# A change to a kernel

A Trainium2 kernel in raw Bass. Each change is traced through the code before it is run; then its result is given, and at the end why.

## The inputs

From the reference program:

~~~python
kernel_name = 'mk_early_fusion_d1_tok_img768_r4_2a2ab4'
~~~

The reference program's inputs, by name, type and shape:

~~~text
x: float32 [32, 3, 96, 96]
txt: float32 [32, 128, 192]
L0_tok_ln1_g: float32 [768]
L0_tok_ln1_b: float32 [768]
L0_tok_W_lin: float32 [768, 192]
L0_tok_b_lin: float32 [192]
L0_tok_ln2_g: float32 [192]
L0_tok_ln2_b: float32 [192]
L0_tok_pos_embedding: float32 [1, 37, 192]
L0_tok_cls_token: float32 [1, 1, 192]
L0_attn_Wq: float32 [192, 192]
L0_attn_bq: float32 [192]
L0_attn_Wk: float32 [192, 192]
L0_attn_bk: float32 [192]
L0_attn_Wv: float32 [192, 192]
L0_attn_bv: float32 [192]
L0_ffn_ln1_g: float32 [192]
L0_ffn_ln1_b: float32 [192]
L0_ffn_in_w: float32 [576, 192]
L0_ffn_in_b: float32 [576]
L0_ffn_out_w: float32 [192, 192]
L0_ffn_out_b: float32 [192]
L0_ffn_mlp_w1: float32 [192, 768]
L0_ffn_mlp_b1: float32 [768]
L0_ffn_mlp_w2: float32 [768, 192]
L0_ffn_mlp_b2: float32 [192]
L0_ffn_ln2_g: float32 [192]
L0_ffn_ln2_b: float32 [192]
L0_ffn_gate_w: float32 [4, 192]
L0_ffn_gate_b: float32 [4]
L0_ffn_exp_w1: float32 [4, 192, 768]
L0_ffn_exp_b1: float32 [4, 768]
L0_ffn_exp_w2: float32 [4, 768, 192]
L0_ffn_exp_b2: float32 [4, 192]
~~~

## The kernel

This version passes the check below. Parts that the changes do not touch are left out, as marked.

~~~python
from contextlib import ExitStack
import numpy as np
import concourse.bass as bass
from concourse import mybir
F32 = mybir.dt.float32
F32R = mybir.dt.float32r
ALU = mybir.AluOpType
ACT = mybir.ActivationFunctionType
AX_X = mybir.AxisListType.X
I32 = mybir.dt.int32
P = 128
B = 32
NPATCH = 36
NIMG = NPATCH + 1
NTXT = 128
S = NIMG + NTXT
SE = S + S % 2
D = 192
# ... lines 19 to 21 left out
NH = 12
HD = D // NH
# ... lines 24 to 27 left out
KH = HID // P
KD = (128, 64)
# ... lines 30 to 33 left out
GT = TB * TG
GROUPS = B * S // GT
# ... lines 36 to 40 left out
RBUF = 3
# ... lines 42 to 48 left out
REGION = ROWS
LIST_ROWS = NE * REGION + GT
BLOCKS = LIST_ROWS // GT
# ... lines 52 to 59 stand in the diff
    return TG if i < FULL else TG // 2
def rows_of(i):
    return TB * parts_of(i)
# ... lines 63 to 65 left out
    return sum(parts_of(j) for j in range(i % 2, i + 1, 2))
# ... lines 67 to 69 left out
HEAD_IN = [2 * (2 * r + half) + c if c < 2 else 8 + 2 * r + half for c in range(3) for half in range(2) for r in range(2)]
V_COLS = [h * HD + e for h in HEAD_IN for e in range(HD)]
SETUP_COLS = (("lnp_g", (KP,)), ("lnp_b", (KP,)), ("fg", (2,)), ("fb", (2,)), ("ln2_b", (D,)), ("wqa", (2, DA)), ("wka", (2, DA)),
              ("wqk", (2, 4, P)), ("wv", (2, D)))
CONST_COLS = (("wlin", (KP, D)), ("lin_bias", (D,)), ("g2", (D,)), ("pos0", (D,)), ("vb", (D,)), ("wva", (2, D)),
# ... lines 75 to 81 stand in the diff
def width(cols):
    return sum(int(np.prod(shape)) for _, shape in cols)
class Steps:
    def __init__(self, sem, eng):
        self.sem, self.eng, self.base, self.k = sem, eng, 0, 0
    def at(self, base):
        self.base, self.k = base, 0
    def link(self, ins):
        self.k += 1
        ins.then_inc(self.sem, 1)
        self.eng.wait_ge(self.sem, self.base + self.k)
# ... lines 93 to 95 left out
def build_program(nc, a, out):
    ctx = ExitStack()
    def sem(name):
        return ctx.enter_context(nc.semaphore(name))
    def sb(stack, name, shape, dt=F32):
        return stack.enter_context(nc.sbuf_tensor(name, shape, dt))
# ... lines 102 to 104 left out
    listd = nc.dram_tensor("expert_rows", [LIST_ROWS, RC], F32, kind="Internal").ap()
    w1d = nc.dram_tensor("expert_w1_parts", [NE, P, 4 * HID], F32, kind="Internal").ap()
    PS = ctx.enter_context(nc.psum_tensor("PS", [P, 8, 512], F32))
# ... lines 108 to 117 left out
    one = ExitStack()
# ... lines 119 to 141 left out
    head_at = sb(one, "head_at", [P, 4], mybir.dt.int32)
    own = sb(one, "own", [P, 4])
# ... lines 144 to 152 stand in the diff
    CN = sb(one, "CN", [P, 3, D])
    CNT = sb(one, "CNT", [P, 2, 3 * P])
# ... lines 155 to 159 left out
    nb = sb(one, "nb", [P, 6, 6])
# ... lines 161 to 168 left out
    for tensor, cols in ((setup_consts, SETUP_COLS), (consts, CONST_COLS)):
        at = 0
        for name, shape in cols:
# ... lines 172 to 174 left out
    wlin = runs["wlin"].rearrange("p (k d) -> p k d", k=KP)
    wqk = runs["wqk"].rearrange("p (k m e) -> p k m e", k=2, m=4)
# ... lines 177 to 183 stand in the diff
    XPB = sb(one, "XPB", [P, 2, PD])
    XNTB = sb(one, "XNTB", [P, KP, P])
    TK = sb(one, "TK", [P, 1 + PTILES, D])
    pmv = sb(one, "pmv", [P, PTILES, 2])
    pneg = sb(one, "pneg", [P, PTILES])
    pve = sb(one, "pve", [P, PTILES])
# ... lines 190 to 197 left out
    XNTS = (XNT, XNTB)
# ... lines 199 to 270 left out
    X = sb(two, "X", [TB, XBUF, TG, D])
# ... lines 272 to 276 left out
    R = (R0, R1, R2)
# ... lines 278 to 302 left out
    yvar_ready = sem("yvar_ready")
# ... lines 304 to 312 left out
    pool_step = sem("pool_step")
# ... lines 314 to 340 left out
    v_ps = sem("v_ps")
    v_ready = sem("v_ready")
# ... lines 343 to 351 stand in the diff
    ctx_ps = sem("ctx_ps")
    ctx_ready = sem("ctx_ready")
# ... lines 354 to 356 left out
    x1_ready = sem("x1_ready")
# ... lines 358 to 400 left out
    def qk_bank(m):
        return (2, 7, 6, 3)[m]
    def patch_bank(t):
# ... lines 404 to 419 stand in the diff
    def prefix_bank(n):
        return 4 if n < GROUPS - 2 else 7
# ... lines 422 to 428 left out
    def _(sp):
# ... lines 430 to 435 left out
        def load_tokens(i):
            for b in range(2):
                sp.dma_start(H[64 * b + 1:64 * b + NIMG, 2, :], tokd[bass.ds((2 * i + b) * NPATCH, NPATCH), :]).then_inc(txt_in, 16)
        def first_tokens():
            for b in range(2):
                sp.dma_start(H[64 * b + 1:64 * b + NIMG, 2, :], TK[NPATCH * b:NPATCH * b + NPATCH, 1, :]).then_inc(txt_in, 16)
# ... lines 442 to 455 left out
        sp.dma_start(TK[:, 2:1 + PTILES, :], a["pos_rows"][:, 2:1 + PTILES, :]).then_inc(pos_in[1], 16)
# ... lines 457 to 462 left out
        def store_tile(i, src, dst, done):
            sp.dma_start(dst[bass.ds(2 * i, 2), NIMG:S, :].rearrange("b p d -> p b d"), src[:, 0:2, :]).then_inc(done, 16)
            for b in range(2):
                sp.dma_start(dst[bass.ds(2 * i + b, 1), 0:NIMG, :].rearrange("o n d -> (o n) d"),
                             src[64 * b:64 * b + NIMG, 2, :]).then_inc(done, 16)
# ... lines 468 to 473 left out
        def x1_store(i):
            sp.wait_ge(x1_ready, i + 1)
# ... lines 476 to 481 left out
        def vec(dst, src):
            sp.dma_start(dst, src).then_inc(vec_in, 16)
# ... lines 484 to 509 left out
        def fill(n):
            for k in range(FILL):
                to = listd[bass.ds(n * FILL * GT + k * GT, GT), :].rearrange("(a p) c -> p a c", p=TB)
# ... lines 513 to 524 left out
        def rows(t, n):
# ... lines 526 to 582 left out
    def _(pool):
# ... lines 584 to 586 left out
        def yrstd(t):
            pool.wait_ge(yvar_ready, t + 1)
            nc.gpsimd.tensor_tensor(yrs[:, t:t + 1], yve[:, t:t + 1], eps_half[:, 0:1], ALU.pow).then_inc(ypow_ready, 1)
            pool.wait_ge(ypow_ready, t + 1)
            nc.gpsimd.tensor_tensor(ynb[:, t:t + 1], yneg[:, t:t + 1], yrs[:, t:t + 1], ALU.mult).then_inc(yrstd_ready, 1)
        def patch_tokens(t):
            pool.wait_ge(ynorm_ready, t)
            y = YN[:, t % 3, :]
            nc.gpsimd.tensor_tensor(y, y, g2, ALU.mult).then_inc(yscaled_ready, 1)
# ... lines 596 to 606 left out
        pool.wait_ge(ident_ready, 1)
        nc.gpsimd.affine_select(out=ident[:, :], in_=ident[:, :], compare_op=ALU.not_equal, fill=1.0, base=0,
# ... lines 609 to 627 stand in the diff
        pool.wait_ge(empty_ready, 1)
        nc.gpsimd.iota(empty[:, :, D + NE].bitcast(I32), [[TB, TG]], base=ROWS, channel_multiplier=1).then_inc(empty_ready, 1)
        nc.gpsimd.iota(token_id[:, :, :], [[GT, GROUPS], [TB, TG]], base=0, channel_multiplier=1).then_inc(empty_ready, 1)
# ... lines 631 to 634 left out
        def residual(i, first=False):
            pool.wait_ge(u_ready, i + 1)
            if not first:
                pool.wait_ge(x1_ready, i)
# ... lines 639 to 641 left out
        def body(i, lin=True, first=False):
# ... lines 643 to 646 left out
            residual(i, first)
            if lin:
                rstd(i + 1, 5)
# ... lines 650 to 655 stand in the diff
        prstd(2)
        positions(1)
# ... lines 658 to 690 left out
        body(0, first=True)
# ... lines 692 to 694 left out
        pool.wait_ge(x1_ready, PAIRS)
        nc.gpsimd.memset(euler[:, :, :], float(np.e)).then_inc(phase_done, 1)
        nc.gpsimd.memset(tri[:, :, :], 1.0).then_inc(pool_step, 1)
        pool.wait_ge(pool_step, 6)
        nc.gpsimd.affine_select(out=tri[:, :, :], in_=tri[:, :, :], compare_op=ALU.is_gt, fill=0.0, base=0,
                                pattern=[[1, LISTS], [-1, LISTS]], channel_multiplier=0).then_inc(pool_step, 1)
        nc.gpsimd.memset(earlier_f[:, :], 1.0).then_inc(pool_step, 1)
        pool.wait_ge(pool_step, 8)
        nc.gpsimd.affine_select(out=earlier_f[:, :], in_=earlier_f[:, :], compare_op=ALU.is_gt, fill=0.0, base=0,
                                pattern=[[1, TB]], channel_multiplier=-1).then_inc(pool_step, 1)
        pool.wait_ge(pool_step, 9)
        nc.gpsimd.memset(ZF[64:P, 1, :], 0.0).then_inc(pool_step, 1)
        pool.wait_ge(pool_step, 10)
# ... lines 708 to 719 left out
        nc.gpsimd.iota(plan[:, 1, :], [[GT, TILES]], base=0, channel_multiplier=0).then_inc(pool_step, 1)
# ... lines 721 to 778 left out
    def _(act):
        def copy(dst, src, scale=1.0):
            return nc.scalar.activation(dst, src, ACT.Copy, scale=scale)
        def scores_of_tokens():
            act.wait_ge(setup_ps, 2)
            copy(AT[:, 0, :], PS[:, 0, 0:DA], float(D) ** -0.5)
            copy(AT[0:65, 1, :], PS[0:65, 0, DA:2 * DA], float(D) ** -0.5).then_inc(setup_act, 1)
        def value_bias_T():
            act.wait_ge(setup_ps, 4)
            copy(vbT[:, 0, :], PS[:, 0, 0:P])
            copy(vbT[:, 1, :], PS[:, 0, P:2 * P]).then_inc(setup_act, 1)
        def transposed(dst, bank, rows, ready):
# ... lines 791 to 809 stand in the diff
            copy(fb_rep[:, 0, :], fb[:, 0:1].to_broadcast([P, P]))
            copy(fb_rep[0:64, 1, :], fb[0:64, 1:2].to_broadcast([64, P])).then_inc(bias_rows_ready, 1)
        def patch_weights(ks):
            act.wait_ge(setup_first_in, 16)
            act.wait_ge(const_first_in, 16)
            for k in ks:
# ... lines 816 to 823 left out
        def centred(t):
            act.wait_ge(mean_ready, t + 1)
            x = XPS[t % PBUF]
            nc.scalar.activation(x[:, :], x[:, :], ACT.Identity, bias=pneg[:, t:t + 1], scale=1.0).then_inc(xn_ready, 1)
        def ynormed(t):
# ... lines 829 to 831 left out
            nc.scalar.activation(YN[:, t % 3, :], YR[:, t % 3, :], ACT.Identity, bias=ynb[:, t:t + 1],
                                 scale=yrs[:, t:t + 1]).then_inc(ynorm_ready, 1)
        def xnT(t):
# ... lines 835 to 837 left out
            to, bank = XNTS[t % 2], patch_bank(t)
            copy(to[:, 0:4, :], PS[:, bank, :].rearrange("p (k c) -> p k c", k=4))
            copy(to[:, 4:6, :], PS[:, bank + 1, 0:2 * P].rearrange("p (k c) -> p k c", k=2)).then_inc(xnT_ready, 1)
        def xaT(j):
            act.wait_ge(xaT_ps, j + 1)
            transposed(XAT, 6, 65, xaT_ready)
        def lin_y(j, m):
            act.wait_ge(lin_y_ps, j * 2 + m + 1)
            copy(YB[0:KA[m], m, :, :], PS[0:KA[m], 6 + m, 0:2 * S].rearrange("p (b q) -> p b q", b=2)).then_inc(lin_y_ready, 1)
        def lin_v(j):
            act.wait_ge(lin_v_ps, j + 1)
            copy(VL[:, 0:2, :], PS[:, 6, 0:2 * D].rearrange("p (b d) -> p b d", b=2))
            copy(VL[:, 2, :], PS[:, 7, 0:D]).then_inc(lin_v_ready, 1)
        def lin_m(j):
            act.wait_ge(lin_m_ps, j * 2 + 1)
            copy(MT[:, :, 0:S], PS[:, 6, 0:2 * S].rearrange("p (b q) -> p b q", b=2))
            act.wait_ge(lin_m_ps, j * 2 + 2)
            for b in range(2):
                own = slice(64 * b, 64 * b + NIMG)
                last = copy(MI[own, b, 0:S], PS[own, 7, 0:S])
            last.then_inc(lin_m_ready, 1)
        def zT(j):
            act.wait_ge(zT_ps, j + 1)
            copy(ZH[:, :], PS[:, 6, 0:2 * D])
            copy(ZS[0:64, :], PS[0:64, 7, 0:2 * D]).then_inc(zT_high, 1)
        def queries(j):
            for v, m in enumerate((0, 0, 2)):
                act.wait_ge(qk_ps, j * 4 + QK_ORDER.index(m) + 1)
                to = Q[:, v, :].rearrange("p (b q) -> p b q", b=2)[:, :, 0:S]
                nc.scalar.activation(to, PS[:, qk_bank(m), 0:2 * SE].rearrange("p (b q) -> p b q", b=2)[:, :, 0:S], ACT.Identity,
# ... lines 868 to 874 stand in the diff
            if f == 1:
                act.wait_ge(h1_ready, PAIRS)
            if f == 0:
                act.wait_ge(v_ready, PAIRS)
                act.wait_ge(ub_ready, PAIRS)
            act.wait_ge(raw_in[f], 64)
            for k in range(2):
                last = copy(w1_parts(f)[:, 2 * k, :], rw1[:, f, k, :])
            last.then_inc(w1hi_ready, 1)
# ... lines 884 to 933 stand in the diff
        centred(0)
        patch_weights(range(4, KP))
# ... lines 936 to 974 left out
        def token_high(n, at):
            act.wait_ge(actT_ps, n + 1)
            copy(XH[:, at, :], PS[:, 0, 0:GT])
            copy(XS[0:64, at, :], PS[0:64, 1, 0:GT]).then_inc(actT_hi, 1)
        token_high(0, 0)
        act.wait_ge(x1_ready, PAIRS)
        nc.scalar.activation(ones[:, :], ident[:, 0:TB], ACT.Copy, scale=0.0, bias=1.0).then_inc(phase_done, 1)
# ... lines 982 to 984 left out
        def scaled(k, to, n=GT):
# ... lines 986 to 999 left out
        def gelu(base, m, bias, n=GT):
            act.wait_ge(up_ps, base + m + 1)
            act.wait_ge(hid_ready, base + m + 1)
            nc.scalar.activation(GF[:, m % 3, 0:n], PS[:, 2 + m % 2, 0:n], ACT.Gelu, bias=bias, scale=1.0).then_inc(gelu_ready, 1)
        def mlp_gelus(n, ms):
            for m in ms:
                gelu(n * KH, m, b1c[:, 0, m:m + 1])
                act.wait_ge(gelu_ready, n * KH + m + 1 + 2)
                copy(GH[0][:, m, :], GF[:, m % 3, :]).then_inc(high_ready, 1)
# ... lines 1009 to 1023 left out
        def turn(i):
            base = (GROUPS + i + 1) * KH
# ... lines 1026 to 1030 left out
            for m in range(KH):
                gelu(base, m, b1c[:, bass.ds(e + 1, 1), m:m + 1].rearrange("p a b -> p (a b)"), rows_of(i + 1))
                if m % 2 == 0:
                    n = rows_of(i + 1)
                    act.wait_ge(gelu_ready, base + m + 1 + 2)
                    copy(GH[(i + 1) % 2][:, m, 0:n], GF[:, m % 3, 0:n]).then_inc(high_ready, 1)
# ... lines 1037 to 1042 left out
        def row_high_out(i):
# ... lines 1044 to 1047 left out
            for t in range(parts_of(i)):
                act.wait_ge(down_ps, GROUPS * TG + parts_to(i) + t + 1)
                nc.scalar.activation(YO[:, at, t, :], PS[0:TB, 4 + t, 0:D], ACT.Copy, scale=cs[:, i, t:t + 1]).then_inc(high_out, 1)
# ... lines 1051 to 1054 left out
    def _(dve):
        steps = Steps(dve_step, dve)
        tt, ts, cp = nc.vector.tensor_tensor, nc.vector.tensor_scalar, nc.vector.tensor_copy
        stt = nc.vector.scalar_tensor_tensor
        def own_masks():
# ... lines 1060 to 1065 stand in the diff
            for k in ks:
                last = ts(wpatch[:, k, :], wlin[:, k, :], lnp_g[:, k:k + 1], None, ALU.mult)
            last.then_inc(wpatch_ready, 1)
# ... lines 1069 to 1076 left out
        def pair_biases():
            dve.wait_ge(setup_ps, 3)
            dve.wait_ge(const_in, 16)
            steps.link(tt(qkb[:, :], qkb[:, :], PS[:, 1, 2 * D:2 * D + 4], ALU.add))
# ... lines 1081 to 1086 stand in the diff
            dve.wait_ge(high_weights_ready, 1)
            for k in range(2):
                for to, w in ((wqkr, wqk[:, k, :, :]), (wvr, wv[:, k, :])):
                    last = stt(to[:, 2 * k + 1], w, fg[:, k:k + 1], to[:, 2 * k].bitcast(F32), ALU.mult, ALU.subtract)
# ... lines 1091 to 1094 left out
        def stats(j, k, src, n):
# ... lines 1096 to 1101 left out
            ts(ve[:, k - 1, 0:n], mv[:, k - 1, 0:n, 1], EPS, None, ALU.add).then_inc(var_ready[k], 1)
# ... lines 1103 to 1107 left out
        def patch_stats(t):
# ... lines 1109 to 1113 left out
            ts(pneg[:, t:t + 1], pmv[:, t, 0:1], -1.0, None, ALU.mult).then_inc(mean_ready, 1)
            ts(pve[:, t:t + 1], pmv[:, t, 1:2], EPS, None, ALU.add).then_inc(pvar_ready, 1)
        def token_stats(t):
# ... lines 1117 to 1125 left out
            ts(yve[:, t:t + 1], ymv[:, t, 1:2], EPS, None, ALU.add).then_inc(yvar_ready, 1)
        def first_patch_tokens():
# ... lines 1128 to 1130 left out
            stt(TK[:, 1, :], Y2[:, :], yrs[:, 0:1], TK[:, 1, :], ALU.mult, ALU.add).then_inc(token_ready, 1)
        def tokens(j):
            dve.wait_ge(txt_in, j * 48 + 48)
            stats(j, 3, lambda t: H[:, t, :], 3)
        def lin_in(j):
            normed(j, 3, lambda t: H[:, t, :], lambda t: XA[:, t, 0:D], 3).then_inc(xa_ready, 1)
        def lin_out(j):
# ... lines 1138 to 1140 left out
            for b in range(2):
                rows = slice(64 * b, 64 * b + 64)
# ... lines 1143 to 1151 left out
            ts(ve[:, 4, :], mv[:, 3, :, 1], 1.0 + EPS, EPS * EPS, ALU.mult, ALU.add).then_inc(var_ready[5], 1)
            ts(ve[:, 3, :], mv[:, 3, :, 1], EPS, None, ALU.add).then_inc(var_ready[4], 1)
# ... lines 1154 to 1157 left out
        def z_low(j):
            dve.wait_ge(zT_high, j + 1)
            tt(ZL[:, :], PS[:, 6, 0:2 * D], ZH[:, :].bitcast(F32), ALU.subtract)
            tt(ZS[64:P, :], PS[0:64, 7, 0:2 * D], ZS[0:64, :].bitcast(F32), ALU.subtract).then_inc(zT_ready, 1)
        def z_out(j):
            dve.wait_ge(rstd_ready[5], j + 1)
            for t in range(3):
                last = ts(Z[:, t, :], H1[:, t, :], mv[:, 3, t, 0:1], rs[:, 4, t:t + 1], ALU.subtract, ALU.mult)
            last.then_inc(z_ready, 1)
# ... lines 1167 to 1194 stand in the diff
            dve.wait_ge(ctx_ps, i * 3 + t + 1)
            src = PS[:, 3 + t, 0:NH * 32].rearrange("p (h e) -> p h e", h=NH)
            steps.link(nc.vector.reciprocal(rec[:, t, :], src[:, :, HD]))
            tt(CN[:, t, :].rearrange("p (h e) -> p h e", h=NH), src[:, :, 0:HD],
               rec[:, t, :].unsqueeze(2).to_broadcast([P, NH, HD]), ALU.mult).then_inc(ctx_ready, 1)
        def normedT(i):
            dve.wait_ge(cnT_ps, i + 1)
            cp(CNT[:, 0, :], PS[:, 0, 0:3 * P])
            cp(CNT[:, 1, :], PS[:, 1, 0:3 * P]).then_inc(cnT_ready, 1)
        def x1_out(i):
# ... lines 1205 to 1208 left out
            tt(X1[:, 2, :], PS[:, 5, 0:D], UB[:, 2, :], ALU.add).then_inc(x1_ready, 1)
        def w1_low(f):
            dve.wait_ge(w1hi_ready, W1_ORDER.index(f) + 1)
            for k in range(2):
                last = tt(w1_parts(f)[:, 2 * k + 1, :], rw1[:, f, k, :], w1_parts(f)[:, 2 * k, :].bitcast(F32), ALU.subtract)
            last.then_inc(w1lo_ready, 1)
        def w2_low(f):
            dve.wait_ge(w2hi_ready, f + 1)
# ... lines 1217 to 1250 stand in the diff
        def last_body(i):
            maxima(i, 0)
# ... lines 1253 to 1273 stand in the diff
            contexts(i, 1)
            contexts(i, 2)
            normedT(i)
            w1_low(3)
# ... lines 1278 to 1313 left out
        body(0, first=True)
        before = steps.base + steps.k
# ... lines 1316 to 1325 left out
        def token_low(n, at):
            dve.wait_ge(actT_hi, n + 1)
            tt(XL[:, at, :], PS[:, 0, 0:GT], XH[:, at, :].bitcast(F32), ALU.subtract)
            tt(XS[64:P, at, :], PS[0:64, 1, 0:GT], XS[0:64, at, :].bitcast(F32), ALU.subtract).then_inc(actT_ready, 1)
# ... lines 1330 to 1332 left out
        cp(pad[:, :], ident[:, 0:1]).then_inc(phase_done, 1)
# ... lines 1334 to 1340 left out
        dve.wait_ge(pool_step, 11)
# ... lines 1342 to 1353 left out
        def row_hidden(i, at, ms):
            base, n = (GROUPS + i) * KH, rows_of(i)
# ... lines 1356 to 1382 left out
        def x2_normed(n):
            to, q = R[n % RBUF], n // RBUF
# ... lines 1385 to 1584 left out
    def _(pe):
        def mm(o, l, r, start=True, stop=True):
            return nc.tensor.matmul(o, l, r, start=start, stop=stop)
        def tr(o, x, rows=P):
            return nc.tensor.transpose(o, x, ident[0:rows, 0:rows])
        def keep_running(bank, n, at=0):
            for _ in range(n):
                tr(PS[:, bank, at:at + P], ident[:, :])
# ... lines 1593 to 1613 left out
        def value_bias_T():
            pe.wait_ge(setup_dve, 1)
            tr(PS[:, 0, 0:P], vb[:, 0:P])
            tr(PS[:, 0, P:2 * P], vb[:, 64:D]).then_inc(setup_ps, 1)
# ... lines 1618 to 1623 left out
        def transpose_set(x, bank, rows, ps):
            for k in range(2):
                w = rows[k]
                o = PS[0:w, bank + k, 0:2 * D].rearrange("p (b c) -> p b c", b=2)
                for b in range(2):
                    tr(o[:, b, 0:P], x[:, b, P * k:P * k + w])
                last = tr(o[:, :, P:D], x[:, 2, P * k:P * k + w])
# ... lines 1631 to 1667 stand in the diff
                pe.wait_ge(ob_ready, 1)
            elif t > 0:
                pe.wait_ge(xnT_ready, t - 1 if t == 7 else t)
            for k in range(KP):
                last = tr(PS[:, patch_bank(t) + k // 4, P * (k % 4):P * (k % 4) + P], XPS[t % PBUF][:, P * k:P * k + P])
            last.then_inc(xnT_ps, 1)
        def patch_tokens(t):
# ... lines 1675 to 1677 left out
            if t >= 2:
                pe.wait_ge(yvar_ready, t - 1)
# ... lines 1680 to 1688 left out
        def lin_y(j, core):
            pe.wait_ge(xaT_ready, j + 1)
            for m in range(2):
                for k in range(2):
                    last = mm(PS[0:KA[m], 6 + m, 0:2 * S].rearrange("p (b q) -> p b q", b=2), AT[0:KA[k], k, P * m:P * m + KA[m]],
                              XAT[0:KA[k], k, :, 0:S], k == 0, k == 1)
                last.then_inc(lin_y_ps, 1)
        def lin_v(j, part):
            pe.wait_ge(lin_y_ready, j * 2 + part + 1)
            if part == 0:
                for b in range(2):
                    for k in range(2):
                        mm(PS[:, 6, b * D:(b + 1) * D], XAT[0:KA[k], k, b, 0:P], wva[0:KA[k], k, :], k == 0, k == 1)
            else:
                for k in range(2):
                    for b in range(2):
                        last = mm(PS[64 * b:64 * b + 64, 7, 0:D], XAT[0:KA[k], k, b, P:D], wva[0:KA[k], k, :], k == 0, k == 1)
                last.then_inc(lin_v_ps, 1)
        def lin_m(j):
            pe.wait_ge(lin_v_ready, j + 1)
            for b in range(2):
                for k in range(2):
                    last = mm(PS[:, 6, b * S:(b + 1) * S], XAT[0:KA[k], k, b, 0:P], YB[0:KA[k], k, b, :], k == 0, k == 1)
            last.then_inc(lin_m_ps, 1)
            for k in range(2):
                for b in range(2):
                    last = mm(PS[64 * b:64 * b + 64, 7, 0:S], XAT[0:KA[k], k, b, P:D], YB[0:KA[k], k, b, :], k == 0, k == 1)
            last.then_inc(lin_m_ps, 1)
# ... lines 1717 to 1739 left out
        def queries_keys(j, ms):
            for m in ms:
# ... lines 1742 to 1744 left out
                cols = lambda t: t[:, :].rearrange("p (b q) -> p b q", b=2)[:, :, 0:SE]
                split_product(o, wqkr[:, :, m, :], cols, True).then_inc(qk_ps, 1)
# ... lines 1747 to 1752 left out
                last = split_product(PS[0:64, 7, b * D:(b + 1) * D], wvr, lambda t: t[:, D * b + P:D * b + D], False)
            last.then_inc(v_ps, 1)
# ... lines 1755 to 1773 stand in the diff
                pe.wait_ge(ctxT_ready, i * 2 + 2)
                pe.wait_ge(ctxT2_ready, i + 1)
            for c in range(3):
                last = tr(PS[:, 3 + t, P * c:P * c + P], CT[:, c, P * t:P * t + P])
# ... lines 1778 to 1784 left out
        def project(i):
            pe.wait_ge(cnT_ready, i + 1)
            for t in range(3):
                o = PS[:, 4, t * D:(t + 1) * D] if t < 2 else PS[:, 5, 0:D]
                for k in range(2):
                    last = mm(o, CNT[:, k, P * t:P * t + P], ow[:, k, :], k == 0, k == 1)
            last.then_inc(proj_ps, 1)
        def body(i, first=False):
            if first:
# ... lines 1794 to 1831 stand in the diff
            contexts(i, 1)
            contexts(i, 2)
# ... lines 1834 to 1838 left out
            project(i)
        def last_body(i):
# ... lines 1841 to 1873 stand in the diff
            contexts(i, 1)
            contexts(i, 2)
            keep_running(6, 3)
# ... lines 1877 to 1919 left out
        body(0, first=True)
# ... lines 1921 to 1934 left out
        def up(s, at, w, ms, gate_of=None):
            n = rows_of(s - GROUPS)
            xh, xl, xs = XH[:, at, 0:n], XL[:, at, 0:n], XS[:, at, 0:n]
            for m in ms:
# ... lines 1939 to 1944 left out
                mm(o, w(3, m), xs, False, True).then_inc(up_ps, 1)
                if gate_of is not None and m >= KH - TG:
                    gate(gate_of, s, m - KH + TG)
        def down(s, gh, gl, w, bias, ts, prefix_of=None, gate_of=None):
            for t in ts:
                bank = PS[0:TB, 4 + t, :]
# ... lines 1951 to 2079 left out
def attention_constants(np_, v):
# ... lines 2081 to 2089 left out
    for k in range(2):
        rows, n = slice(128 * k, 128 * k + KD[k]), KD[k]
        for name, w, bias in (("wqa", "Wq", "bq"), ("wka", "Wk", "bk")):
            c[name][0:n, k, 0:D], c[name][0:n, k, D] = v[w][rows], v[bias][rows]
        c["wva"][0:n, k] = v["WvT"][rows]
        for at in range(0, 128, n):
            to = slice(at, at + n)
# ... lines 2097 to 2103 left out
def position_rows(np_, v):
    rows = np_.zeros((128, 1 + PTILES, D), np_.float32)
# ... lines 2106 to 2136 left out
~~~

## The check

Each version is built for the chip and then run in the instruction-level simulator with its race detector on. The run must end, and the outputs must be finite and agree with the reference within bounds. A version can fail by a data race, a semaphore race, a deadlock, NaN or inf, wrong values, a read of memory that it has not written, or a refusal by the build. The simulator fills memory that was never written with NaN and refuses most reads of bytes that still belong to an earlier tile.

## Change 1, to the kernel above

~~~diff
--- before.py
+++ after.py
@@ -52,8 +52,9 @@
 FILL = 3
 assert BLOCKS % FILL == 0 and BLOCKS // FILL == PAIRS - 1
 FILLED = 16 * (BLOCKS + 1)
-PXW = NTXT + 64 + S
-TILE_OF = (0, 2, 1)
+TILE_OF = (2, 0, 1)
+KEYS_OF = (0, 2, 1)
+SLOT = (1, 0, 2)
 HEAD_SCALE = float(HD) ** -0.5
 W1_ORDER = (1, 2, 0, 3, 4)
 def parts_of(i):
@@ -75,7 +76,6 @@
               ("ob", (D,)), ("qkb", (4,)))
 SETUP_FIRST = 2 * KP + 4 + D
 CONST_FIRST = KP * D + D
-ON_ACT = (1, 3, 5, 7, 9, 11, 13, 15, 17)
 PTILES = B * NPATCH // P
 assert PTILES * P == B * NPATCH
 PBUF = 4
@@ -144,9 +144,15 @@
     qb = sb(one, "qb", [P, 6])
     Q = sb(one, "Q", [P, 3, 2 * D])
     sb(one, "spare_one", [P, 3 * 2 * D - 4 * P])
-    K = sb(one, "K", [P, 2, 2, NIMG + S])
+    sb(one, "spare_keys", [P, 2 * 2 * (NIMG + S)])
     VX = sb(one, "VX", [P, 2, 2, NH, 32])
-    PX = sb(one, "PX", [P, 2, 3, PXW])
+    K = sb(one, "K", [P, 3, 2 * D])
+    nbx = sb(one, "nbx", [P, 3, P])
+    max_row_at = sb(one, "max_row_at", [P, 4], mybir.dt.int32)
+    max_row = sb(one, "max_row", [P, 4])
+    ks = sb(one, "ks", [P, 4])
+    kb = sb(one, "kb", [P, 4])
+    sb(one, "spare_probs", [P, 560])
     CT = sb(one, "CT", [P, 3, 3 * P])
     ow = sb(one, "ow", [P, 2, D])
     rec = sb(one, "rec", [P, 3, NH])
@@ -177,7 +183,8 @@
     wqa, wka, wv, wva = (runs[name].rearrange("p (k d) -> p k d", k=2) for name in ("wqa", "wka", "wv", "wva"))
     lnp_g, lnp_b, fg, fb, ln2_b = (runs[name] for name in ("lnp_g", "lnp_b", "fg", "fb", "ln2_b"))
     lin_bias, g2, pos0, qkb, vb, ob = (runs[name] for name in ("lin_bias", "g2", "pos0", "qkb", "vb", "ob"))
-    PT = sb(one, "PT", [P, 6, 3, 2 * D])
+    PT = sb(one, "PT", [P, 3, 4, 3 * S])
+    sb(one, "spare_pt", [P, 6 * 3 * 2 * D - 3 * 4 * 3 * S - 4])
     empty = sb(one, "empty", [TB, TG, RC])
     H1 = sb(one, "H1", [P, 3, D])
     X1 = sb(one, "X1", [P, 3, D])
@@ -343,9 +350,9 @@
     score_ps = sem("score_ps")
     max_ready = sem("max_ready")
     prob_ready = sem("prob_ready")
-    probT_ps = sem("probT_ps")
-    probT_dve_ready = sem("probT_dve_ready")
-    probT_act_ready = sem("probT_act_ready")
+    max_T_ps = sem("max_T_ps")
+    qmax_ready = sem("qmax_ready")
+    scoreT_ps = sem("scoreT_ps")
     ctxT_ps = sem("ctxT_ps")
     ctxT_ready = sem("ctxT_ready")
     ctxT2_ready = sem("ctxT2_ready")
@@ -404,16 +411,6 @@
         return 0 if t == 6 else 4
     def token_bank(t):
         return {PTILES - 2: 1, PTILES - 1: 5}.get(t, 2 + t % 2)
-    def copies_up_to(g, on_act):
-        return sum((k in ON_ACT) == on_act for k in range(g + 1))
-    def probT_views(g):
-        u, c = g // 3, g % 3
-        t, r = TILE_OF[u // 2], u % 2
-        src = PS[:, 4 + g % 2, 0:3 * P]
-        dst = PT[:, 3 * r + c, :, :]
-        if t < 2:
-            return dst[:, :, D * t:D * t + P], src.rearrange("p (h q) -> p h q", h=3)
-        return dst.rearrange("p h (b q) -> p h b q", b=2)[:, :, :, P:D], src.rearrange("p (h b q) -> p h b q", h=3, b=2)
     HALF = (range(KH // 2), range(KH // 2, KH))
     GATE_AT = 2 * D
     PREFIX_AT = GATE_AT + TG * NE
@@ -609,19 +606,19 @@
                                 pattern=[[-1, P]], channel_multiplier=1).then_inc(ident_ready, 1)
         nc.gpsimd.memset(eps_half[:, :], -0.5).then_inc(pool_step, 1)
         nc.gpsimd.memset(XA[:, :, D:DA], 1.0).then_inc(pool_step, 1)
+        nc.gpsimd.iota(max_row_at[:, :], [[-8, 4]], base=56, channel_multiplier=1)
         nc.gpsimd.iota(head_at[:, :], [[-HD, 4]], base=64, channel_multiplier=1).then_inc(pool_step, 1)
         for b in range(2):
             nc.gpsimd.memset(CT[:, :, 2 * P + 64 * b + NIMG:2 * P + 64 * b + 64], 1.0)
         nc.gpsimd.memset(MT[:, :, S:D], 0.0)
         nc.gpsimd.memset(MI[:, :, :], 0.0)
-        nc.gpsimd.memset(PX[:, :, :, S:NTXT + 64], 0.0).then_inc(pool_step, 1)
+        nc.gpsimd.memset(nbx[:, :, :], 0.0).then_inc(pool_step, 1)
         nc.gpsimd.memset(VX[:, 0, :, :, HD + 1:32], 0.0)
         nc.gpsimd.memset(VX[:, 0, :, :, HD:HD + 1], 1.0)
         nc.gpsimd.memset(VX[:, 1, :, :, :], 0.0).then_inc(vx_zeroed, 1)
         pool.wait_ge(vx_zeroed, 1)
-        for half in range(2):
-            own = VX[64 * half:64 * half + NIMG, 1, :, :, HD:HD + 1].rearrange("p b (g s r) e -> p (b g) s r e", s=2, r=2)
-            last = nc.gpsimd.memset(own[:, :, half], 1.0)
+        for b in range(2):
+            last = nc.gpsimd.memset(VX[64 * b:64 * b + NIMG, 1, b, :, HD:HD + 1], 1.0)
         last.then_inc(pool_step, 1)
         pool.wait_ge(pool_step, 5)
         nc.gpsimd.memset(empty[:, :, :], 0.0).then_inc(empty_ready, 1)
@@ -650,6 +647,7 @@
                 rstd(i + 1, 4)
         prstd(0)
         positions(0)
+        nc.gpsimd.memset(K[:, :, :].rearrange("p v (b q) -> p v b q", b=2)[:, :, :, S:D], 0.0)
         nc.gpsimd.memset(Q[:, :, :].rearrange("p v (b q) -> p v b q", b=2)[:, :, :, S:D], 0.0).then_inc(qk_zeroed, 1)
         prstd(1)
         yrstd(0)
@@ -791,19 +789,9 @@
             copy(dst[:, 0, :, :], PS[:, bank, 0:2 * D].rearrange("p (b c) -> p b c", b=2))
             copy(dst[0:rows, 1, :, :], PS[0:rows, bank + 1, 0:2 * D].rearrange("p (b c) -> p b c", b=2)).then_inc(ready, 1)
         def exps(i, u):
-            act.wait_ge(max_ready, i * 6 + u + 1)
-            if u >= 2:
-                act.wait_ge(probT_ps, i * 18 + 3 * (u - 2) + 3)
-            for c in range(3):
-                for r in range(2):
-                    to = r * (NTXT + 64)
-                    last = nc.scalar.activation(PX[:, u % 2, c, to:to + S], PS[:, 2 * (u % 2) + r, c * S:(c + 1) * S], ACT.Exp,
-                                                bias=nb[:, u, 3 * r + c:3 * r + c + 1], scale=-1.0)
-            last.then_inc(prob_ready, 1)
-        def probsT(i, *gs):
-            for g in gs:
-                act.wait_ge(probT_ps, i * 18 + g + 1)
-                copy(*probT_views(g)).then_inc(probT_act_ready, 1)
+            act.wait_ge(scoreT_ps, i * 6 + u + 1)
+            h = slice(2 * (u % 2), 2 * (u % 2) + 2)
+            nc.scalar.activation(PT[:, KEYS_OF[u // 2], h, :], PS[:, h, 0:3 * S], ACT.Exp, bias=nbx[:, 0, 0:1], scale=-1.0).then_inc(prob_ready, 1)
         def bias_rows():
             act.wait_ge(setup_first_in, 16)
             copy(lnp_rep[:, :, :], lnp_b[:, :].unsqueeze(2).to_broadcast([P, KP, P]))
@@ -868,7 +856,7 @@
                                      bias=qb[:, v:v + 1], scale=own[:, v % 2:v % 2 + 1]).then_inc(q_ready, 1)
         def contextsT(i, b):
             act.wait_ge(ctxT_ps, i * 2 + b + 1)
-            src = PS[:, 2 * b, 0:2 * D].rearrange("p (c q) -> p c q", c=2)
+            src = PS[:, 4 - 4 * b, 0:2 * D].rearrange("p (c q) -> p c q", c=2)
             copy(CT[:, 0:2, P * b:P * b + P], src[:, :, 0:P])
             copy(CT[:, 0:2, 2 * P + 64 * b:2 * P + 64 * b + NIMG], src[:, :, P:S]).then_inc(ctxT_ready, 1)
         def w1_high(f):
@@ -884,50 +872,32 @@
         def w2_high(f):
             copy(w2r[:, f, :, 0:D], rw2[:, f, :, :]).then_inc(w2hi_ready, 1)
         def body(i):
+            xaT(i + 1)
+            lin_y(i + 1, 0)
+            lin_y(i + 1, 1)
+            lin_v(i + 1)
+            lin_m(i + 1)
             exps(i, 0)
             exps(i, 1)
-            probsT(i, 1)
-            xaT(i + 1)
-            probsT(i, 3)
-            lin_y(i + 1, 0)
-            lin_y(i + 1, 1)
             exps(i, 2)
-            probsT(i, 5)
-            lin_v(i + 1)
-            probsT(i, 7)
             exps(i, 3)
-            lin_m(i + 1)
-            probsT(i, 9)
             exps(i, 4)
-            probsT(i, 11)
             exps(i, 5)
-            probsT(i, 13)
-            probsT(i, 15)
-            probsT(i, 17)
             contextsT(i, 0)
             contextsT(i, 1)
             zT(i + 1)
             queries(i + 1)
         def last_body(i):
+            w1_high(1)
+            w1_high(2)
+            w1_high(0)
             exps(i, 0)
             exps(i, 1)
-            w1_high(1)
-            probsT(i, 1)
-            probsT(i, 3)
-            probsT(i, 5)
             exps(i, 2)
             exps(i, 3)
-            w1_high(2)
-            probsT(i, 7)
-            probsT(i, 9)
-            probsT(i, 11)
             exps(i, 4)
             exps(i, 5)
-            probsT(i, 13)
-            probsT(i, 15)
-            w1_high(0)
             contextsT(i, 0)
-            probsT(i, 17)
             contextsT(i, 1)
             w1_high(3)
         bias_rows()
@@ -1060,6 +1030,8 @@
             dve.wait_ge(pool_step, 5)
             steps.link(ts(head_at[:, :], head_at[:, :], 31, None, ALU.bitwise_and))
             steps.link(ts(own[:, :], head_at[:, :], HD, None, ALU.is_lt))
+            steps.link(ts(max_row_at[:, :], max_row_at[:, :], 31, None, ALU.bitwise_and))
+            steps.link(ts(max_row[:, :], max_row_at[:, :], 1, None, ALU.is_lt))
         def patch_weights(ks):
             dve.wait_ge(setup_first_in, 16)
             dve.wait_ge(const_first_in, 16)
@@ -1081,6 +1053,9 @@
             tt(vb[:, :], vb[:, :], PS[:, 1, D:2 * D], ALU.add).then_inc(setup_dve, 1)
             ts(qb[:, 0:2], own[:, 0:2], qkb[:, 0:1], None, ALU.mult)
             ts(qb[:, 2:3], own[:, 0:1], qkb[:, 2:3], None, ALU.mult)
+            steps.link(ts(ks[:, :], max_row[:, :], HEAD_SCALE, -HEAD_SCALE, ALU.mult, ALU.add))
+            for at, m in ((0, 1), (1, 1), (2, 3)):
+                stt(kb[:, at:at + 1], ks[:, at:at + 1], qkb[:, m:m + 1], max_row[:, at:at + 1], ALU.mult, ALU.subtract)
             nc.vector.memset(mx[:, 0, 0:1], 0.0).then_inc(h1_stored, 1)
             nc.vector.memset(mx[:, 0, 1:2], 0.0).then_inc(x1_stored, 1)
         def weights_low():
@@ -1167,28 +1142,36 @@
         def values(j):
             dve.wait_ge(v_ps, j + 1)
             cp(VX[:, 0, :, :, 0:HD], PS[:, 6, 0:2 * D].rearrange("p (b h e) -> p b h e", b=2, h=NH))
-            for half in range(2):
-                dst = VX[64 * half:64 * half + NIMG, 1, :, :, 0:HD].rearrange("p b (g s r) e -> p (b g) s r e", s=2, r=2)[:, :, half]
-                src = PS[0:NIMG, 7, 0:2 * D].rearrange("p (g s f) -> p g s f", g=6, s=2)[:, :, half, :]
-                last = cp(dst, src.rearrange("p g (r e) -> p g r e", r=2))
+            for b in range(2):
+                last = cp(VX[64 * b:64 * b + NIMG, 1, b, :, 0:HD], PS[0:NIMG, 7, b * D:(b + 1) * D].rearrange("p (h e) -> p h e", h=NH))
             last.then_inc(v_ready, 1)
         def maxima(i, u):
             dve.wait_ge(score_ps, i * 6 + u + 1)
-            src = PS[:, 2 * (u % 2):2 * (u % 2) + 2, 0:3 * S].rearrange("p a (s k) -> p a s k", s=3)
-            nc.vector.tensor_reduce(nb[:, u, :].rearrange("p (a s) -> p a s", a=2), src, AX_X, ALU.min).then_inc(max_ready, 1)
-        def probsT(i, *gs):
-            for g in gs:
-                dve.wait_ge(probT_ps, i * 18 + g + 1)
-                cp(*probT_views(g)).then_inc(probT_dve_ready, 1)
+            a = 2 * (u % 2)
+            src = PS[:, a:a + 2, 0:3 * S].rearrange("p a (s k) -> p a s k", s=3)
+            to = nbx[:, TILE_OF[u // 2], 32 * a:32 * a + 64].rearrange("p (a s x) -> p a s x", a=2, s=4)[:, :, 1:4, 0]
+            nc.vector.tensor_reduce(to, src, AX_X, ALU.min).then_inc(max_ready, 1)
+        def queries_max(i, s):
+            dve.wait_ge(max_T_ps, i * 3 + s + 1)
+            t = TILE_OF[s]
+            for c in range(3):
+                if t < 2:
+                    q, m = Q[:, c, D * t:D * t + P], PS[:, 4 + s % 2, 0:P]
+                else:
+                    q = Q[:, c, :].rearrange("p (b q) -> p b q", b=2)[:, :, P:D]
+                    m = PS[:, 4 + s % 2, 0:P].rearrange("p (b q) -> p b q", b=2)
+                last = stt(q, m, max_row[:, SLOT[c]:SLOT[c] + 1], q, ALU.mult, ALU.add)
+            last.then_inc(qmax_ready, 1)
         def keys(j, m):
             dve.wait_ge(qk_ps, j * 4 + QK_ORDER.index(m) + 1)
-            for at, key, n in ((0, P, NIMG), (NIMG, 0, S)):
-                cols = PS[:, qk_bank(m), 0:2 * SE].rearrange("p (b q) -> p b q", b=2)[:, :, key:key + n]
-                last = ts(K[:, m // 2, :, at:at + n], cols, qkb[:, m:m + 1], -HEAD_SCALE, ALU.add, ALU.mult)
+            cols = PS[:, qk_bank(m), 0:2 * SE].rearrange("p (b q) -> p b q", b=2)[:, :, 0:S]
+            for at in ((0, 1) if m == 1 else (2,)):
+                to = K[:, at, :].rearrange("p (b q) -> p b q", b=2)[:, :, 0:S]
+                last = ts(to, cols, ks[:, at:at + 1], kb[:, at:at + 1], ALU.mult, ALU.add)
             last.then_inc(k_ready, 1)
         def contextsT(i):
             dve.wait_ge(ctxT_ps, i * 2 + 2)
-            src = PS[:, 1, 0:2 * D].rearrange("p (b q) -> p b q", b=2)
+            src = PS[:, 5, 0:2 * D].rearrange("p (b q) -> p b q", b=2)
             cp(CT[:, 2, 0:2 * P].rearrange("p (b q) -> p b q", b=2), src[:, :, 0:P])
             cp(CT[:, 2, 2 * P:3 * P].rearrange("p (b q) -> p b q", b=2)[:, :, 0:NIMG], src[:, :, P:S]).then_inc(ctxT2_ready, 1)
         def contexts(i, t):
@@ -1217,34 +1200,28 @@
             tt(w2r[:, f, :, D:2 * D], rw2[:, f, :, :], w2r[:, f, :, 0:D].bitcast(F32), ALU.subtract).then_inc(w2lo_ready, 1)
         def body(i, more=True, first=False):
             lin_in(i + 1)
+            maxima(i, 0)
+            maxima(i, 1)
             if not first:
                 x1_out(i - 1)
-            maxima(i, 0)
-            maxima(i, 1)
+            maxima(i, 2)
+            maxima(i, 3)
+            queries_max(i, 0)
             values(i)
-            probsT(i, 0)
-            maxima(i, 2)
-            probsT(i, 2)
-            maxima(i, 3)
-            probsT(i, 4)
-            probsT(i, 6)
-            probsT(i, 8)
+            queries_max(i, 1)
             maxima(i, 4)
-            probsT(i, 10)
             maxima(i, 5)
-            probsT(i, 12)
+            queries_max(i, 2)
             lin_out(i + 1)
-            probsT(i, 14)
-            probsT(i, 16)
             z_out(i + 1)
             u_out(i + 1, False)
+            if more:
+                tokens(i + 2)
             contextsT(i)
             contexts(i, 0)
             z_low(i + 1)
             contexts(i, 1)
             contexts(i, 2)
-            if more:
-                tokens(i + 2)
             normedT(i)
             keys(i + 1, 1)
             keys(i + 1, 3)
@@ -1253,21 +1230,15 @@
             maxima(i, 1)
             x1_out(i - 1)
             values(i)
-            probsT(i, 0)
-            probsT(i, 2)
             maxima(i, 2)
             maxima(i, 3)
-            probsT(i, 4)
-            w1_low(1)
-            probsT(i, 6)
-            probsT(i, 8)
+            queries_max(i, 0)
+            queries_max(i, 1)
             maxima(i, 4)
             maxima(i, 5)
+            queries_max(i, 2)
+            w1_low(1)
             w1_low(2)
-            probsT(i, 10)
-            probsT(i, 12)
-            probsT(i, 14)
-            probsT(i, 16)
             w1_low(0)
             contextsT(i)
             contexts(i, 0)
@@ -1631,37 +1602,49 @@
             last.then_inc(ps, 1)
         def scores(i, s):
             t = TILE_OF[s]
-            if s > 0:
-                pe.wait_ge(prob_ready, i * 6 + 2 * s)
-            for c in range(3):
+            if s == 1:
+                pe.wait_ge(max_ready, i * 6 + 2)
+            if s == 2:
+                pe.wait_ge(prob_ready, i * 6 + 2)
+            for c in (1, 0, 2):
                 if s == 0:
                     pe.wait_ge(k_ready, i * 2 + 2)
                     pe.wait_ge(q_ready, i * 3 + max(c + 1, 2))
                 for g in range(4):
-                    rows = slice(32 * g, 32 * g + 32)
-                    q, k = Q[rows, c, :], K[rows, c // 2, :, (1 - g % 2) * NIMG:(1 - g % 2) * NIMG + S]
+                    rows, at = slice(32 * g, 32 * g + 32), SLOT[c] * S
                     if t < 2:
-                        last = mm(PS[:, g, c * S:c * S + S], q[:, D * t:D * t + P], k[:, t, :])
+                        last = mm(PS[:, g, at:at + S], Q[rows, c, D * t:D * t + P], K[rows, SLOT[c], D * t:D * t + S])
                     else:
                         for b in range(2):
-                            last = mm(PS[64 * b:64 * b + 64, g, c * S:c * S + S], q[:, D * b + P:D * b + D], k[:, b, :])
+                            last = mm(PS[64 * b:64 * b + 64, g, at:at + S], Q[rows, c, D * b + P:D * b + D], K[rows, SLOT[c], D * b:D * b + S])
                     if c == 2 and g % 2 == 1:
                         last.then_inc(score_ps, 1)
-        def copied(i, g):
-            if g in ON_ACT:
-                pe.wait_ge(probT_act_ready, i * len(ON_ACT) + copies_up_to(g, True))
+        def max_T(i, s, first=False):
+            pe.wait_ge(max_ready, i * 6 + 2 * s + 2)
+            if s < 2 and not first:
+                pe.wait_ge(x1_ready, i)
+            if s == 1 and first:
+                pe.wait_ge(yvar_ready, PTILES)
+            if s == 2:
+                pe.wait_ge(qmax_ready, i * 3 + 1)
+            tr(PS[:, 4 + s % 2, 0:P], nbx[:, TILE_OF[s], :]).then_inc(max_T_ps, 1)
+        def scores_T(i, s):
+            t = KEYS_OF[s]
+            if s < 2:
+                pe.wait_ge(max_ready, i * 6 + 4 + 2 * s)
             else:
-                pe.wait_ge(probT_dve_ready, i * (18 - len(ON_ACT)) + copies_up_to(g, False))
-        def transpose_probs(i, *gs):
-            for g in gs:
-                u, c = g // 3, g % 3
-                if c == 0:
-                    pe.wait_ge(prob_ready, i * 6 + u + 1)
-                if g >= 2:
-                    copied(i, g - 2)
-                for slot, col in enumerate((0, PXW - NTXT, NTXT)):
-                    last = tr(PS[:, 4 + g % 2, P * slot:P * slot + P], PX[:, u % 2, c, col:col + P])
-                last.then_inc(probT_ps, 1)
+                pe.wait_ge(prob_ready, i * 6 + 4)
+            pe.wait_ge(qmax_ready, i * 3 + min(2 + s, 3))
+            for c in (1, 0, 2):
+                for g in range(4):
+                    rows, at = slice(32 * g, 32 * g + 32), SLOT[c] * S
+                    if t < 2:
+                        last = mm(PS[:, g, at:at + S], K[rows, SLOT[c], D * t:D * t + P], Q[rows, c, D * t:D * t + S])
+                    else:
+                        for b in range(2):
+                            last = mm(PS[64 * b:64 * b + 64, g, at:at + S], K[rows, SLOT[c], D * b + P:D * b + D], Q[rows, c, D * b:D * b + S])
+                    if c == 2 and g % 2 == 1:
+                        last.then_inc(scoreT_ps, 1)
         def patches_T(t):
             pe.wait_ge(xn_ready, t + 1)
             if t == 6:
@@ -1755,19 +1738,13 @@
         def contexts_T(i, b):
             if b == 0:
                 pe.wait_ge(v_ready, i + 1)
-                for g in range(12):
-                    if all((k in ON_ACT) != (g in ON_ACT) for k in range(g + 1, 12)):
-                        copied(i, g)
+            pe.wait_ge(prob_ready, i * 6 + 4 + 2 * b)
             for c in range(3):
-                if b == 1:
-                    copied(i, 12 + c)
-                    copied(i, 15 + c)
-                bank, col = (2 * b, c * D) if c < 2 else (1, b * D)
+                bank, col = (4 - 4 * b, c * D) if c < 2 else (5, b * D)
                 for k in range(2):
                     for j in range(4):
-                        half, r = j // 2, j % 2
                         last = mm(PS[32 * j:32 * j + 32, bank, col:col + S], VX[:, k, b, 4 * c + j, :],
-                                  PT[:, 3 * r + c, half if k == 0 else 2, D * b:D * b + S], k == 0, k == 1)
+                                  PT[:, b if k == 0 else 2, j, SLOT[c] * S:SLOT[c] * S + S], k == 0, k == 1)
             last.then_inc(ctxT_ps, 1)
         def contexts(i, t):
             if t == 0:
@@ -1794,38 +1771,22 @@
                 pe.wait_ge(yvar_ready, PTILES - 1)
             scores(i, 0)
             values(i)
-            if not first:
-                pe.wait_ge(x1_ready, i)
-            transpose_probs(i, 0)
-            if first:
-                pe.wait_ge(yvar_ready, PTILES)
-            transpose_probs(i, 1)
+            scores(i, 1)
+            max_T(i, 0, first)
             tokens_T(i + 1, True)
-            transpose_probs(i, 2)
-            scores(i, 1)
-            transpose_probs(i, 3)
+            max_T(i, 1, first)
             lin_y(i + 1, True)
-            transpose_probs(i, 4)
-            transpose_probs(i, 5)
+            scores_T(i, 0)
+            scores(i, 2)
             lin_v(i + 1, 0)
             lin_v(i + 1, 1)
-            transpose_probs(i, 6)
-            transpose_probs(i, 7)
+            max_T(i, 2)
             lin_m(i + 1)
-            transpose_probs(i, 8)
-            scores(i, 2)
-            transpose_probs(i, 9)
+            scores_T(i, 1)
             lin_tokens(i + 1, 0)
-            transpose_probs(i, 10)
             lin_tokens(i + 1, 1)
-            transpose_probs(i, 11)
-            transpose_probs(i, 12)
-            transpose_probs(i, 13)
+            scores_T(i, 2)
             contexts_T(i, 0)
-            transpose_probs(i, 14)
-            transpose_probs(i, 15)
-            transpose_probs(i, 16)
-            transpose_probs(i, 17)
             contexts_T(i, 1)
             z_T(i + 1)
             contexts(i, 0)
@@ -1841,33 +1802,22 @@
             scores(i, 0)
             values(i)
             pe.wait_ge(v_ready, i + 1)
-            keep_running(6, 4)
-            pe.wait_ge(x1_ready, i)
-            transpose_probs(i, 0)
-            transpose_probs(i, 1)
-            transpose_probs(i, 2)
-            keep_running(6, 4)
+            keep_running(6, 8)
             scores(i, 1)
-            transpose_probs(i, 3)
-            transpose_probs(i, 4)
-            transpose_probs(i, 5)
-            keep_running(6, 10)
-            transpose_probs(i, 6)
-            transpose_probs(i, 7)
-            transpose_probs(i, 8)
-            keep_running(6, 4)
+            max_T(i, 0)
+            keep_running(6, 8)
+            max_T(i, 1)
+            keep_running(6, 8)
+            scores_T(i, 0)
+            keep_running(6, 8)
             scores(i, 2)
-            transpose_probs(i, 9)
-            transpose_probs(i, 10)
-            transpose_probs(i, 11)
-            keep_running(6, 10)
-            transpose_probs(i, 12)
-            transpose_probs(i, 13)
-            transpose_probs(i, 14)
+            keep_running(6, 8)
+            max_T(i, 2)
+            scores_T(i, 1)
+            keep_running(6, 8)
+            scores_T(i, 2)
             contexts_T(i, 0)
-            transpose_probs(i, 15)
-            transpose_probs(i, 16)
-            transpose_probs(i, 17)
+            keep_running(6, 8)
             contexts_T(i, 1)
             keep_running(6, 8)
             contexts(i, 0)
~~~

### Trace

1. The hunks, in order.
 - Constants: `PXW` goes; `TILE_OF = (2, 0, 1)`, `KEYS_OF = (0, 2, 1)` and `SLOT = (1, 0, 2)` come; `ON_ACT` goes.
 - SBUF: `K` becomes [P, 3, 384]; `nbx`, `max_row_at`, `max_row`, `ks`, `kb` and spares replace `PX`; `PT` becomes [P, 3, 4, 495] plus a spare.
 - Semaphores: the `probT_*` set is replaced by `max_T_ps`, `qmax_ready`, `scoreT_ps`.
 - Helpers `copies_up_to` and `probT_views` are removed.
 - Pool: iota of `max_row_at`, zeros in `nbx` and the `K` padding, new ones layout in `VX`.
 - ACT: `exps` reads banks 0-3 and writes `PT`; `contextsT` reads banks 4 and 0; both bodies are reordered.
 - DVE: masks, `ks`/`kb`, `values`, `maxima` into `nbx`, `queries_max` into `Q`, `keys`, bank 5 in `contextsT`, bodies reordered.
 - PE: `scores`, `max_T` (banks 4, 5), `scores_T` (banks 0-3), `contexts_T` (banks 4, 0, 5), bodies reordered.

2. Space. Old `PX` is 2·3·357 = 2142 words. The new group is 1152 + 384 + 16 + 560 = 2112. `spare_keys` keeps the old `K` size of 808. `PT` plus spare is 5940 + 968 = 6908 against 6912. Nothing grows.

3. Do the max rows and columns agree? `max_row_at` is p + 56 - 8c, masked by 31, zero at p mod 32 = 8, 16, 24 for c = 0, 1, 2. `maxima` writes column 32g + 8(slot + 1), from `[:, :, 1:4, 0]` with x = 8. The transpose puts that on row 32g + 8, 16 or 24. For c = 0 the own rows are below 16 and slot 1 uses row 16; c = 1 owns rows from 16 up and slot 0 uses row 8; c = 2 owns rows below 16 and slot 2 uses row 24. Each max row is one where `Q` is zero. They agree.

4. Is the arithmetic right? `ks` is 0 at the max row and -HEAD_SCALE elsewhere, and `kb` is -1 there and -HEAD_SCALE·bias elsewhere. So `K` holds -1 at the max row. After `stt(q, m, max_row, q, mult, add)`, `Q` holds the minimum of the negated scores there. `scores_T` gives max - score, and `Exp` with `scale=-1.0` gives exp(score - max). The bias `nbx[:, 0, 0:1]` is column 0, zeroed by Pool and never written by `maxima`. Padding keys give exp(0) = 1, met by zeros of `VX[:, 1]` beyond row 64b + 36 and in the other sample's half. The values close.

5. Operands. `queries_max` has one PSUM tensor input (`m`), and `q` and its scalar are in SBUF, which the Trainium skill's PSUM page allows. The rows of a `scores_T` bank end at 495, within 512 fp32. Each row tile g writes its own bank g. Legal.

6. Are banks 4 and 5 free for `max_T`? For i > 0 `pe.wait_ge(x1_ready, i)` covers the projection of pair i - 1. For i = 0, bank 5 holds the last token tile and `yvar_ready, PTILES` covers it. The third transpose reuses bank 4 after `qmax_ready, i * 3 + 1`. `contexts_T` follows `scores_T(i, 2)`, which waited for qmax 3. No race there.

7. Are banks 0-3 handed over? `scores(i, 1)` waits `max_ready` 6i + 2; `scores_T(i, 0)` waits 6i + 4; `scores(i, 2)` waits `prob_ready` 6i + 2, so both exps have read the banks; `scores_T(i, 1)` waits `max_ready` 6i + 6; `scores_T(i, 2)` waits `prob_ready` 6i + 4. The data is ordered. The question is whether each wait can be met in the queues' orders.

8. DVE against PE for i = 0. DVE runs `lin_in(1)`, maxima 0 and 1, maxima 2 and 3, `queries_max(0)`, `values`, `queries_max(1)`. PE supplies scores 0, values, scores 1, `max_T(0)`, `tokens_T(1)`, `max_T(1)`. Each printed DVE wait up to `queries_max(1)` has its increment earlier on PE. The waits inside `tokens_T` are left out. Then PE issues `lin_y(1)` and `scores_T(0, 0)`, which waits `max_ready` 4 and `qmax_ready` 2. Both are met.

9. ACT against PE for i = 0. The ACT body is now `xaT(1)`, `lin_y(1, 0)`, `lin_y(1, 1)`, `lin_v(1)`, `lin_m(1)`, and only then `exps(0, 0)` and `exps(0, 1)`. The PE body goes on with `scores(i, 2)`, then `lin_v(i + 1, 0)`, `lin_v(i + 1, 1)`.
 - PE at `scores(0, 2)`: `if s == 2: pe.wait_ge(prob_ready, i * 6 + 2)`, so prob_ready ≥ 2. The only increments are in `exps`, one per call, and these are the first two.
 - ACT before any `exps`: `lin_v(1)` has `act.wait_ge(lin_v_ps, j + 1)`, so lin_v_ps ≥ 2. The printed increment is `last.then_inc(lin_v_ps, 1)` in PE `lin_v(j, 1)`, once per pair. Pair 0 gives the first, and pair 1's is the call after `scores(0, 2)`.

10. Could something let one side through? The wait stands in the issuing engine's own stream, so PE cannot reach `lin_v(1, 1)` past `scores(0, 2)`, and ACT cannot reach `exps(0, 0)` past `lin_v(1)`. `prob_ready` is 0 on entry, since no earlier pair has run exps. PE waits for prob_ready 2 and ACT waits for lin_v_ps 2, for ever. In the old ACT body `exps(i, 0)`, `exps(i, 1)` and `exps(i, 2)` stood before `lin_v(i + 1)`, so that cycle did not exist. A middle trip has the same shape: prob_ready 6i + 2 against lin_v_ps i + 2.

11. The remaining places. `last_body` on ACT has no `lin_v` or `lin_m`, and its `w1_high` calls wait on raw loads and counts such as `v_ready, PAIRS`, which DVE gives in its own `last_body` before the exps are needed. `contexts_T` waits `prob_ready` 6i + 4 and then 6i + 6; with `KEYS_OF` = (0, 2, 1) sample 0 needs tiles 0 and 2, the first four exps. These are sound, but the run does not get there.

12. Weighing. Layout, arithmetic, bank hand-over and operands close as printed. The cycle of step 9 is met in the first pair body, on every schedule, from printed waits and increments alone. No earlier race or unwritten read was found before it. The forecast is a hang with PE at `scores(0, 2)` and ACT at `lin_v(1)`.

Verdict before the run: it deadlocks (chance of passing: 3 in 100).

### Result

The version deadlocked.

~~~text
DeadlockException: Deadlock detected!
simulate(): machine quiescent with 59 timeline(s) still parked — deadlock:
  core 0 I-126: parked on SemWait { wait: SyncWait { sync_type: semaphore, id: 158, ant_name: Some("h1_ready"), wait_mode: sem_ge_imm, wait_value: Some(2), wait_reg: None }, receive_overhead_ns: 0 }
  core 0 I-1619: parked on SemWait { wait: SyncWait { sync_type: semaphore, id: 140, ant_name: Some("var_ready5"), wait_mode: sem_ge_imm, wait_value: Some(2), wait_reg: None }, receive_overhead_ns: 35 }
  core 0 I-2547: parked on SemWait { wait: SyncWait { sync_type: semaphore, id: 153, ant_name: Some("lin_v_ps"), wait_mode: sem_ge_imm, wait_value: Some(2), wait_reg: None }, receive_overhead_ns: 8 }
[cut]
~~~

## Trying a fix

Step 9 found the cycle: `lin_v_ps` with `wait_value: Some(2)` is ACT's wait in `lin_v(1)`, before its first `exps`. With PE's order and waits kept, `exps(i, 0)` and `exps(i, 1)` must precede it. Separately, `contexts_T` now pairs bank j with head slot j, whereas `HEAD_IN` pairs slot 2·half + r with bank 2·r + half.

~~~diff
--- before.py
+++ after.py
@@ -876,8 +876,8 @@
             lin_y(i + 1, 0)
             lin_y(i + 1, 1)
+            exps(i, 0)
+            exps(i, 1)
             lin_v(i + 1)
             lin_m(i + 1)
-            exps(i, 0)
-            exps(i, 1)
             exps(i, 2)
             exps(i, 3)
@@ -1745,5 +1745,5 @@
                     for j in range(4):
                         last = mm(PS[32 * j:32 * j + 32, bank, col:col + S], VX[:, k, b, 4 * c + j, :],
-                                  PT[:, b if k == 0 else 2, j, SLOT[c] * S:SLOT[c] * S + S], k == 0, k == 1)
+                                  PT[:, b if k == 0 else 2, 2 * (j % 2) + j // 2, SLOT[c] * S:SLOT[c] * S + S], k == 0, k == 1)
             last.then_inc(ctxT_ps, 1)
         def contexts(i, t):
~~~

PE issues `lin_y` and `scores_T(i, 0)` before `scores(i, 2)`, so both exps can run and give `prob_ready` 6i + 2; `lin_v` then proceeds. The permuted index restores the old pairing of probabilities and values, at slots 1 and 2, which the hang hid. No count or space changes. The risks left are overlaid buffers and left-out waits around the moved `tokens` and `w1_high`, which rest on unprinted lines. Chance of passing: 77 in 100.

The patched version passed the check.

The run confirms that the two hunks together pass, on the simulator and not on a chip. The first cures the cycle and keeps the change; it gives up having `lin_v` and `lin_m` ahead of the first two `exps` on ACT. Moving PE's `scores(i, 2)` behind `lin_m(i + 1)` would break the cycle too, so the two `exps` need not be the ones to move; `max_T(i, 2)`, which waits for `max_ready` 6i + 6, would then have to move behind `scores(i, 2)` as well. That order was not run. No run tested either hunk alone, so the head permutation rests on the code.

## Why change 1 failed

The deciding rule comes from the code: a wait stands in its engine's own stream, so an increment behind it cannot release the other engine that it depends on. Before the change ACT had three `exps` ahead of `lin_v(i + 1)`. The Trainium skill's page on debugging hangs lists unsatisfiable semaphore waits as a cause of hangs, so a chip would hang too (not run).

The second rule: both operands of a product must name the same head. `probT_views` and `contexts_T` did this before, through `half` and `r`.

The trace in hindsight. The forecast was right, and steps 9 and 10 decided it.

Step 4, "The values close.", and step 12, "Layout, arithmetic, bank hand-over and operands close as printed", are false. `HEAD_IN` puts row group 2r + half at position 2·half + r, while `contexts_T` took `PT[..., j, ...]`. For j = 1 and 2 the probabilities met the other head's values. The patched version takes `2 * (j % 2) + j // 2`, which gives 0, 2, 1, 3. The deadlock hid this fault, and its wrong values were never seen in a run; the pass of the patched version agrees with the new index.

Step 8 left open the waits inside `tokens_T`. The first result shows that they were met: ACT's wait for `lin_v_ps` 2 stands behind `xaT(1)` and both calls of `lin_y`, whose PE parts come after `tokens_T(1)`. PE's own parked line is not among those shown; its place at `scores(0, 2)` follows from the code.

To carry over. When stages are reordered on several engines, walk each engine's new order against the waits of the others, for the first trip, a middle trip and the last. When a layout step is dropped, recompute which head each index names, from the constant that permutes the values.
